# Limit on how many indirect scatters and gathers the GpSimd queue keeps in flight

A Trainium2 kernel in raw Bass, reviewed for correctness before it was run.

## The reference

~~~python
import numpy as np
import jax
import jax.numpy as jnp
def _softmax(x, axis=-1):
    return jax.nn.softmax(x, axis=axis)
def _gelu(x):
    return jax.nn.gelu(x, approximate=True)
def _silu(x):
    return jax.nn.silu(x)
def _sigmoid(x):
    return jax.nn.sigmoid(x)
def _layernorm(x, axis=-1, eps=1e-05):
    m = jnp.mean(x, axis=axis, keepdims=True)
    v = jnp.var(x, axis=axis, keepdims=True)
    return (x - m) / jnp.sqrt(v + eps)
def _scatter_add(tgt, idx, src, axis=0):
    return tgt.at[idx].add(src)
def _segment_sum(src, seg, n):
    return jax.ops.segment_sum(src, seg, n)
kernel_name = 'mk_macaron_d2_jaxref_r8_36fe85'
def setup_inputs(seed: int=0):
    np.random.seed(seed)
    _w = jnp.asarray
    def _L0_attn_setup():
        import jax, jax.numpy as jnp
        import numpy as np
        H = 8
        SPARSITY = 0.1
        key = jax.random.key(seed)
        ks = jax.random.split(key, 16)
        B, S, D = (2, 256, 128)
        g2 = H * H
        std = 0.02
        inp = {'x': jax.random.normal(ks[0], (B, S, D), dtype=jnp.float32), 'Wq': jax.random.normal(ks[1], (D, D)) * std, 'bq': jnp.zeros((D,)), 'Wk': jax.random.normal(ks[2], (D, D)) * std, 'bk': jnp.zeros((D,)), 'Wv': jax.random.normal(ks[3], (D, D)) * std, 'bv': jnp.zeros((D,)), 'Wo': jax.random.normal(ks[4], (D, D)) * std, 'bo': jnp.zeros((D,)), 'Wd': jax.random.normal(ks[5], (g2, g2)) * std, 'bd': jnp.zeros((g2,)), 'Wg': jax.random.normal(ks[6], (g2, D)) * std, 'bg': jnp.zeros((g2,)), 'Wgp': jax.random.normal(ks[7], (D, g2)) * std, 'bgp': jnp.zeros((D,))}
        return inp
    _L0_attn_in = _L0_attn_setup()
    def _L0_ffn_setup():
        import jax, jax.numpy as jnp
        import numpy as np
        ALPHA = 1.702
        LIMIT = 9.0
        TOP_K = 2
        def swiglu(x):
            g, v = (x[..., 0::2], x[..., 1::2])
            g = jnp.clip(g, None, LIMIT)
            v = jnp.clip(v, -LIMIT, LIMIT)
            return g * jax.nn.sigmoid(ALPHA * g) * (v + 1)
        key = jax.random.key(seed)
        ks = jax.random.split(key, 6)
        B, L, D = (2, 256, 128)
        E, F = (8, 256)
        s_gate = 1.0 / np.sqrt(D)
        s1 = 1.0 / np.sqrt(D)
        s2 = 1.0 / np.sqrt(F)
        return {'x': jax.random.normal(ks[0], (B, L, D), dtype=jnp.float32), 'gate_w': jax.random.normal(ks[1], (D, E), dtype=jnp.float32) * s_gate, 'dense_1_w': jax.random.normal(ks[2], (E, 2 * F, D), dtype=jnp.float32) * s1, 'dense_1_b': jnp.zeros((E, 2 * F), dtype=jnp.float32), 'dense_2_w': jax.random.normal(ks[3], (E, D, F), dtype=jnp.float32) * s2, 'dense_2_b': jnp.zeros((E, D), dtype=jnp.float32)}
    _L0_ffn_in = _L0_ffn_setup()
    def _L1_attn_setup():
        import jax, jax.numpy as jnp
        import numpy as np
        D_MODEL = 128
        N_HEADS = 16
        D_KEYS = 64
        D_LLM = 128
        LN_EPS = 1e-12
        key = jax.random.key(seed)
        ks = jax.random.split(key, 14)
        B, L, S = (2, 256, 256)
        AH = N_HEADS * D_KEYS
        w = 0.02
        return {'target_embedding': jax.random.normal(ks[0], (B, L, D_MODEL), jnp.float32), 'source_embedding': jax.random.normal(ks[1], (S, D_LLM), jnp.float32), 'value_embedding': jax.random.normal(ks[2], (S, D_LLM), jnp.float32), 'Wq': jax.random.normal(ks[3], (D_MODEL, AH), jnp.float32) * w, 'bq': jnp.zeros((AH,), jnp.float32), 'Wk': jax.random.normal(ks[4], (D_LLM, AH), jnp.float32) * w, 'bk': jnp.zeros((AH,), jnp.float32), 'Wv': jax.random.normal(ks[5], (D_LLM, AH), jnp.float32) * w, 'bv': jnp.zeros((AH,), jnp.float32), 'Wo': jax.random.normal(ks[6], (AH, D_MODEL), jnp.float32) * w, 'bo': jnp.zeros((D_MODEL,), jnp.float32), 'ln_g': jnp.ones((D_MODEL,), jnp.float32), 'ln_b': jnp.zeros((D_MODEL,), jnp.float32)}
    _L1_attn_in = _L1_attn_setup()
    def _L1_ffn_setup():
        import jax, jax.numpy as jnp
        import numpy as np
        B, S, D, H, E, K = (4, 128, 128, 256, 8, 2)
        key = jax.random.key(seed)
        ks = jax.random.split(key, 5)
        s = 0.02
        return {'x': jax.random.normal(ks[0], (B, S, D), jnp.float32), 'W1': jax.random.normal(ks[1], (E, H, D), jnp.float32) * s, 'b1': jnp.zeros((E, H), jnp.float32), 'W2': jax.random.normal(ks[2], (E, D, H), jnp.float32) * s, 'b2': jnp.zeros((E, D), jnp.float32), 'Wg': jax.random.normal(ks[3], (E, D), jnp.float32) * s, 'bg': jnp.zeros((E,), jnp.float32)}
    _L1_ffn_in = _L1_ffn_setup()
    _d = {'L0_attn_x': _L0_attn_in['x'], 'L0_attn_Wq': _L0_attn_in['Wq'], 'L0_attn_bq': _L0_attn_in['bq'], 'L0_attn_Wk': _L0_attn_in['Wk'], 'L0_attn_bk': _L0_attn_in['bk'], 'L0_attn_Wv': _L0_attn_in['Wv'], 'L0_attn_bv': _L0_attn_in['bv'], 'L0_attn_Wo': _L0_attn_in['Wo'], 'L0_attn_bo': _L0_attn_in['bo'], 'L0_attn_Wd': _L0_attn_in['Wd'], 'L0_attn_bd': _L0_attn_in['bd'], 'L0_attn_Wg': _L0_attn_in['Wg'], 'L0_attn_bg': _L0_attn_in['bg'], 'L0_attn_Wgp': _L0_attn_in['Wgp'], 'L0_attn_bgp': _L0_attn_in['bgp'], 'L0_ffn_gate_w': _L0_ffn_in['gate_w'], 'L0_ffn_dense_1_w': _L0_ffn_in['dense_1_w'], 'L0_ffn_dense_1_b': _L0_ffn_in['dense_1_b'], 'L0_ffn_dense_2_w': _L0_ffn_in['dense_2_w'], 'L0_ffn_dense_2_b': _L0_ffn_in['dense_2_b'], 'L1_attn_source_embedding': _L1_attn_in['source_embedding'], 'L1_attn_value_embedding': _L1_attn_in['value_embedding'], 'L1_attn_Wq': _L1_attn_in['Wq'], 'L1_attn_bq': _L1_attn_in['bq'], 'L1_attn_Wk': _L1_attn_in['Wk'], 'L1_attn_bk': _L1_attn_in['bk'], 'L1_attn_Wv': _L1_attn_in['Wv'], 'L1_attn_bv': _L1_attn_in['bv'], 'L1_attn_Wo': _L1_attn_in['Wo'], 'L1_attn_bo': _L1_attn_in['bo'], 'L1_attn_ln_g': _L1_attn_in['ln_g'], 'L1_attn_ln_b': _L1_attn_in['ln_b'], 'L1_ffn_W1': _L1_ffn_in['W1'], 'L1_ffn_b1': _L1_ffn_in['b1'], 'L1_ffn_W2': _L1_ffn_in['W2'], 'L1_ffn_b2': _L1_ffn_in['b2'], 'L1_ffn_Wg': _L1_ffn_in['Wg'], 'L1_ffn_bg': _L1_ffn_in['bg']}
    _x0 = _d['L0_attn_x']
    _d['L0_attn_x'] = jax.random.normal(jax.random.fold_in(jax.random.key(seed), 1), (8, 256, 128), dtype=_x0.dtype)
    del _x0
    return _d
def reference(L0_attn_x, L0_attn_Wq, L0_attn_bq, L0_attn_Wk, L0_attn_bk, L0_attn_Wv, L0_attn_bv, L0_attn_Wo, L0_attn_bo, L0_attn_Wd, L0_attn_bd, L0_attn_Wg, L0_attn_bg, L0_attn_Wgp, L0_attn_bgp, L0_ffn_gate_w, L0_ffn_dense_1_w, L0_ffn_dense_1_b, L0_ffn_dense_2_w, L0_ffn_dense_2_b, L1_attn_source_embedding, L1_attn_value_embedding, L1_attn_Wq, L1_attn_bq, L1_attn_Wk, L1_attn_bk, L1_attn_Wv, L1_attn_bv, L1_attn_Wo, L1_attn_bo, L1_attn_ln_g, L1_attn_ln_b, L1_ffn_W1, L1_ffn_b1, L1_ffn_W2, L1_ffn_b2, L1_ffn_Wg, L1_ffn_bg):
    def _L0_attn_ref(x, Wq, bq, Wk, bk, Wv, bv, Wo, bo, Wd, bd, Wg, bg, Wgp, bgp):
        import jax, jax.numpy as jnp
        import numpy as np
        H = 8
        SPARSITY = 0.1
        B, S, D = x.shape
        Dh = D // H
        scale = Dh ** (-0.5)
        k = max(int(S * SPARSITY), 1)
        def heads(W, b):
            return (x @ W.T + b).reshape(B, S, H, Dh).transpose(0, 2, 1, 3)
        Q, K, V = (heads(Wq, bq), heads(Wk, bk), heads(Wv, bv))
        scores = jnp.einsum('bhqd,bhkd->bhqk', Q, K) * scale
        thr = jax.lax.top_k(scores, k)[0][..., k - 1:k]
        masked = jnp.where(scores >= thr, scores, -jnp.inf)
        probs = jax.nn.softmax(masked, axis=-1)
        attn = jnp.einsum('bhqk,bhkd->bhqd', probs, V)
        attn = attn.transpose(0, 2, 1, 3).reshape(B, S, D)
        g2 = H * H
        distilled = (attn.reshape(-1, g2) @ Wd.T + bd).reshape(B, S, D)
        gate = jax.nn.sigmoid(x.mean(axis=1) @ Wg.T + bg)
        gate = (gate @ Wgp.T + bgp)[:, None, :]
        mixed = gate * distilled + (1.0 - gate) * attn
        return mixed @ Wo.T + bo
    def _L0_ffn_ref(x, gate_w, dense_1_w, dense_1_b, dense_2_w, dense_2_b):
        import jax, jax.numpy as jnp
        import numpy as np
        ALPHA = 1.702
        LIMIT = 9.0
        TOP_K = 2
        def swiglu(x):
            g, v = (x[..., 0::2], x[..., 1::2])
            g = jnp.clip(g, None, LIMIT)
            v = jnp.clip(v, -LIMIT, LIMIT)
            return g * jax.nn.sigmoid(ALPHA * g) * (v + 1)
        B, L, D = x.shape
        xf = x.reshape(B * L, D)
        gate = xf @ gate_w
        weights, sel = jax.lax.top_k(gate, k=TOP_K)
        weights = jax.nn.softmax(weights, axis=-1)
        h = jnp.einsum('ecd,td->tec', dense_1_w, xf) + dense_1_b[None]
        h = swiglu(h)
        y = jnp.einsum('edf,tef->ted', dense_2_w, h) + dense_2_b[None]
        y_sel = jnp.take_along_axis(y, sel[:, :, None], axis=1)
        out = jnp.einsum('tkd,tk->td', y_sel, weights)
        return out.reshape(B, L, D)
    def _L1_attn_ref(target_embedding, source_embedding, value_embedding, Wq, bq, Wk, bk, Wv, bv, Wo, bo, ln_g, ln_b):
        import jax, jax.numpy as jnp
        import numpy as np
        D_MODEL = 128
        N_HEADS = 16
        D_KEYS = 64
        D_LLM = 128
        LN_EPS = 1e-12
        B, L, _ = target_embedding.shape
        S = source_embedding.shape[0]
        H, E = (N_HEADS, D_KEYS)
        q = (target_embedding @ Wq + bq).reshape(B, L, H, E)
        k = (source_embedding @ Wk + bk).reshape(S, H, E)
        v = (value_embedding @ Wv + bv).reshape(S, H, E)
        eq = jax.nn.elu(q)
        ek = jax.nn.elu(k)
        qn = eq / jnp.linalg.norm(eq, axis=-1, keepdims=True)
        kn = ek / jnp.linalg.norm(ek, axis=-1, keepdims=True)
        scores = jnp.einsum('blhe,she->bhls', qn, kn)
        scale = 1.0 / np.sqrt(E).astype(np.float32)
        A = jax.nn.softmax(scale * scores, axis=-1)
        ctx = jnp.einsum('bhls,she->blhe', A, v).reshape(B, L, H * E)
        h = ctx @ Wo + bo
        x = h + target_embedding
        mu = jnp.mean(x, axis=-1, keepdims=True)
        var = jnp.mean(jnp.square(x - mu), axis=-1, keepdims=True)
        return (x - mu) / jnp.sqrt(var + LN_EPS) * ln_g + ln_b
    def _L1_ffn_ref(x, W1, b1, W2, b2, Wg, bg):
        import jax, jax.numpy as jnp
        import numpy as np
        B, S, D, H, E, K = (4, 128, 128, 256, 8, 2)
        b, s, d = x.shape
        xt = x.reshape(-1, d)
        gate_logits = xt @ Wg.T + bg
        w, idx = jax.lax.top_k(gate_logits, K)
        w = jax.nn.softmax(w, axis=1)
        h = jax.nn.relu(jnp.einsum('td,ehd->eth', xt, W1) + b1[:, None, :])
        y = jnp.einsum('eth,eoh->eto', h, W2) + b2[:, None, :]
        comb = (jax.nn.one_hot(idx, E, dtype=xt.dtype) * w[..., None]).sum(axis=1)
        out = jnp.einsum('eto,te->to', y, comb)
        return out.reshape(b, s, d)
    x = L0_attn_x
    x = x + 0.5 * _L0_ffn_ref(_layernorm(x, axis=-1), L0_ffn_gate_w, L0_ffn_dense_1_w, L0_ffn_dense_1_b, L0_ffn_dense_2_w, L0_ffn_dense_2_b)
    x = x + _L0_attn_ref(_layernorm(x, axis=-1), L0_attn_Wq, L0_attn_bq, L0_attn_Wk, L0_attn_bk, L0_attn_Wv, L0_attn_bv, L0_attn_Wo, L0_attn_bo, L0_attn_Wd, L0_attn_bd, L0_attn_Wg, L0_attn_bg, L0_attn_Wgp, L0_attn_bgp)
    x = x + 0.5 * _L0_ffn_ref(_layernorm(x, axis=-1), L0_ffn_gate_w, L0_ffn_dense_1_w, L0_ffn_dense_1_b, L0_ffn_dense_2_w, L0_ffn_dense_2_b)
    x = x + 0.5 * _L1_ffn_ref(_layernorm(x, axis=-1), L1_ffn_W1, L1_ffn_b1, L1_ffn_W2, L1_ffn_b2, L1_ffn_Wg, L1_ffn_bg)
    x = x + _L1_attn_ref(_layernorm(x, axis=-1), L1_attn_source_embedding, L1_attn_value_embedding, L1_attn_Wq, L1_attn_bq, L1_attn_Wk, L1_attn_bk, L1_attn_Wv, L1_attn_bv, L1_attn_Wo, L1_attn_bo, L1_attn_ln_g, L1_attn_ln_b)
    x = x + 0.5 * _L1_ffn_ref(_layernorm(x, axis=-1), L1_ffn_W1, L1_ffn_b1, L1_ffn_W2, L1_ffn_b2, L1_ffn_Wg, L1_ffn_bg)
    return x
_drawn_inputs = setup_inputs
def setup_inputs(seed=0):
    import zlib
    import numpy as np
    out = dict(_drawn_inputs(seed))
    spreads = {'L0_attn_bq': (0.0, 0.385),
     'L0_attn_bk': (0.0, 2.0),
     'L0_attn_bv': (0.0, 0.1),
     'L0_attn_bo': (0.0, 0.1),
     'L0_attn_bd': (0.0, 0.8),
     'L0_attn_bg': (0.0, 0.8),
     'L0_attn_bgp': (0.0, 0.609),
     'L0_ffn_dense_1_b': (0.0, 0.1),
     'L0_ffn_dense_2_b': (0.0, 0.1),
     'L1_attn_bq': (0.0, 2.0),
     'L1_attn_bk': (0.0, 2.0),
     'L1_attn_bv': (0.0, 0.277),
     'L1_attn_bo': (0.0, 0.1),
     'L1_attn_ln_g': (1.0, 0.2),
     'L1_attn_ln_b': (0.0, 0.1),
     'L1_ffn_b1': (0.0, 0.8),
     'L1_ffn_b2': (0.0, 0.1),
     'L1_ffn_bg': (0.0, 0.1)}
    factors = {'L0_attn_Wd': 8.0,
     'L0_attn_Wg': 34.277,
     'L0_attn_Wgp': 5.929,
     'L1_attn_source_embedding': 64.0,
     'L1_attn_value_embedding': 8.0,
     'L1_attn_Wq': 64.0,
     'L1_attn_Wk': 64.0,
     'L1_attn_Wv': 8.0,
     'L1_ffn_W1': 2.848}
    for name, (base, spread) in spreads.items():
        noise = np.random.default_rng([zlib.crc32(name.encode()), seed]).standard_normal(out[name].shape)
        drawn = base * np.exp(spread * noise) if base else spread * noise
        out[name] = jnp.asarray(drawn.astype(out[name].dtype))
    for name, factor in factors.items():
        out[name] = (out[name] * factor).astype(out[name].dtype)
    return out
~~~

## The kernel before

This version passed the check below.

Parts that the change does not touch are left out, as marked.

~~~python
from contextlib import ExitStack
import numpy as np
import concourse.bass as bass
from concourse import mybir
P = 128
F32 = mybir.dt.float32
BF16 = mybir.dt.bfloat16
U32 = mybir.dt.uint32
ALU = mybir.AluOpType
ACT = mybir.ActivationFunctionType
B, S, D = 8, 256, 128
T = B * S
NT = T // P
CT = 4
CN = CT * P
NC = NT // CT
E = 8
PARTS = 3
ALPHA, LIMIT = 1.702, 9.0
LN_EPS, LN_EPS2 = 1e-5, 1e-12
H0, DH0 = 8, 16
TOPK = max(int(S * 0.1), 1)
ROUNDS = -(-TOPK // 8)
H1, DH1 = 16, 64
FB = H1 // 2
GT = 3 * CT
BS = 256
NBLK = (2 * GT * P - E) // BS + E
CAP = GT * P
AREAS = E * CAP // BS + NBLK - 2 * GT * P // BS
AHEAD_T, AHEAD_F, SLOTS, XSLOTS = 3, 2, 8, 6
GY, YSLOTS = 8, 4
# ... lines 33 to 47 left out
PKB, NB = fields(("identb", P), ("sel", E * P), ("blkT", FB // 2 * P))
def build(nc, packed, packed_b, x_in, out):
    ctx = ExitStack()
    with ctx:
        def sb(name, cols, dt=F32, rows=P):
            return ctx.enter_context(nc.sbuf_tensor(name, [rows, cols], dt))
        def sem(name):
            return ctx.enter_context(nc.semaphore(name))
# ... lines 56 to 60 left out
        bank = [ctx.enter_context(nc.psum_tensor(f"bank{i}", [P, CN], F32)) for i in range(8)]
# ... lines 62 to 79 left out
        SILU_MAX = float(ALPHA * LIMIT / (1.0 + np.exp(-ALPHA * LIMIT)))
        W = {"m0": dict(w1=0, w2=512, b2=768, b1=896, all=900), "m1": dict(w1=0, w2=256, b2=512, b1=640, all=642)}
        tab = {k: nc.dram_tensor(f"tab_{k}", (E * P, W[k]["all"]), F32).ap() for k in W}
        b2d = nc.dram_tensor("b2d", (E, D), F32).ap()
        xsc = nc.dram_tensor("xsc", (AREAS * BS, D), F32).ap()
        ys = nc.dram_tensor("ys", (NBLK * BS, D), F32).ap()
# ... lines 86 to 89 left out
        sgM, vbM, hbM = sb("sgM", 2 * CN), sb("vbM", 2 * CN), sb("hbM", 2 * CN)
        yg = sb("yg", 2 * GY * D)
        xnS = sb("xnS", T)
        b1p = sb("b1p", 4 * E)
# ... lines 94 to 100 left out
        midx = sb("midx", NT * 8, U32)
        idf, eq, O = sb("idf", 2 * NT), sb("eq", 2 * NT * E), sb("O", GT * E, BF16)
        comb, comb2 = [sb(f"comb{n}", CT * E) for n in range(2)], sb("comb2", CT * E)
        pw = [sb(f"pw{n}", 2 * NT) for n in range(2)]
        nb, low, base, cum = sb("nb", E), sb("low", E * E), sb("base", E), sb("cum", E)
        pos, posk, posf = sb("pos", GT * E), sb("posk", 2 * GT * E), sb("posf", 2 * GT)
        posu = [sb(f"posu{n}", 2 * GT, U32) for n in range(2)]
        offs, posg = sb("offs", 4 * E), [sb(f"posg{n}", 2 * GT, U32) for n in range(2)]
        delta, bsum, gd = sb("delta", E), sb("bsum", NBLK), sb("gd", 2 * GT)
        rmap = [sb(f"rmap{n}", NBLK, mybir.dt.int32) for n in range(2)]
        beyond, em = sb("beyond", NBLK * E), sb("em", NBLK)
# ... lines 112 to 121 left out
        VT = qn[:, FB * S:2 * FB * S]
        VO = sb("VO", H1 * 2 * W1)
        sS = sb("sS", 4 * 2 * S)
        AT = [hb, sS]
# ... lines 126 to 157 left out
        R = sems("route", "stats mv veps rstd xn T xnT logits lg top ids dif th pwe pw O")
        M = sems("moe", "rank place off posu map bT bTe h sg vc hb y ye xa x")
        s_sc = sem("s_sc")
        s_xl = [sem(f"s_xl{n}") for n in range(XSLOTS)]
        s_wl = [sem(f"s_wl{n}") for n in range(SLOTS)]
        s_ys = [sem(f"s_ys{n}") for n in range(YSLOTS)]
        s_g = [sem(f"s_g{n}") for n in range(GY)]
        F = sems("all", "comb cT cTe b2 b2x h ev vc hb y x")
        A = sems("a0", "stats mv veps rstd nmr xn T xT q qe k ke V Ve th gp gate S c tk negm e mask p PT pT PV den nrm "
                       "aT aTe ds wo1 mixt o x")
        C = sems("a1", "stats mv veps rstd xn T xT q rr mn ex eq sq ss ln rs qn S e PV den acc "
                       "stats2 mv2 end x VT VTe VO VOe keep")
        ZEROS = (AREAS - E * CAP // BS) * BS * D // P
        ORDER = (0, 1, 2, 3)
# ... lines 172 to 183 left out
        PLACE_PART = 3
        PLACES = 3 * PLACE_PART + 16
        class Sorted:
# ... lines 187 to 202 left out
            def tile(self, t):
                return self.parts[t // CT].tile(t % CT)
# ... lines 205 to 224 left out
        PARTS_ = sorted([u.m for u in (D0, D1, D2, D3)] + [m for g in (S0, S1, S2, S3) for m in g.parts], key=lambda m: m.q)
# ... lines 226 to 236 left out
        def pe_T(e, m):
            e.wait_ge(R["xn"], m.q + 1)
            after(e, R["xnT"], m.q)
            for t in range(CT):
                i = e.transpose(m.T[:, t * P:t * P + P], xnS[:, m.tile(t)], cst("ident"))
            i.then_inc(R["T"], 1)
        def pe_logits(e, m):
# ... lines 244 to 247 left out
            for t in range(CT):
                i = e.matmul(m.of(m.logits, E)[:, t * E:t * E + E], xnT[:, m.tile(t)], cst(m.k + "_gw"), start=True, stop=True)
# ... lines 250 to 397 left out
        LEAD, S_FIRST = 3, 5
# ... lines 399 to 541 left out
        BLOCKS = FB * (NC + 1)
        PAIRS = FB * NC
# ... lines 544 to 555 left out
        FIRST = -4
# ... lines 557 to 562 left out
        LATE_XN = 3 * FB + 2
        LAST_LOGITS, LAST_RANK = 3 * FB + 3, 3 * FB + 4
# ... lines 565 to 796 left out
        def act_xn(e, m):
            e.wait_ge(R["rstd"], m.q + 1)
            after(e, s_sc, 16 * 2 * GT * m.scattered)
            r = rstdM[m.q % 4]
            for t in range(CT):
                i = e.activation(xnS[:, m.tile(t)], x[:, m.tile(t)], ACT.Identity, bias=r[:, CT + t:CT + t + 1], scale=r[:, t:t + 1])
# ... lines 803 to 861 left out
        def act_block_store(e, g, n):
            b = g.first + n
            e.wait_ge(M["ye"], b + 1)
            if n == 0:
                after(e, M["x"], GT * g.i)
            e.dma_start(ys[n * BS:(n + 1) * BS, :].rearrange("(p t) d -> p (t d)", p=P),
                        ysb[b % YSLOTS][:, :]).then_inc(s_ys[b % YSLOTS], 16)
# ... lines 869 to 1191 left out
        def stats_steps(e, m):
# ... lines 1193 to 1198 left out
            elif m.stage == 2:
                e.wait_ge(M["x"], GT * S1.i + S1.order.index(m.c * CT + CT - 1) + 1)
            else:
                e.wait_ge(C["x"], ORDER.index(m.c) + 1)
            for t in range(CT):
                i = e.bn_stats(statsM[m.q % 4][:, 6 * t:6 * t + 6], x[:, m.tile(t)])
# ... lines 1205 to 1219 left out
        def dve_xn(e, m):
            e.wait_ge(R["rstd"], m.q + 1)
            for t in range(CT):
                i = e.tensor_scalar(xnS[:, m.tile(t)], x[:, m.tile(t)], mvM[m.q % 4][:, 2 * t:2 * t + 1],
# ... lines 1224 to 1295 left out
        def place_part_steps(e, m):
# ... lines 1297 to 1309 left out
            to = slice(m.slot * CT, m.slot * CT + CT)
            e.tensor_reduce(three(posf[:, :], GT)[:, :, to], posk[:, 0:2 * CT * E].rearrange("p (j t e) -> p j t e", j=2, e=E),
                            axis=mybir.AxisListType.X, op=ALU.add).then_inc(M["place"], 1)
            yield
            e.wait_ge(M["place"], done + 3)
            e.tensor_copy(three(posu[g.p][:, :], GT)[:, :, to], three(posf[:, :], GT)[:, :, to]).then_inc(M["posu"], 1)
        def dve_place_part(e, m):
            for _ in place_part_steps(e, m):
                pass
        def place_end_steps(e, g):
# ... lines 1320 to 1364 left out
            for j in range(2):
                i = e.tensor_tensor(three(posk[:, j * GT * E:(j + 1) * GT * E], E), three(eq[:, j * NT * E:j * NT * E + GT * E], E),
                                    rows_of(delta[:, :], GT, E), ALU.mult)
            i.then_inc(M["place"], 1)
            yield
# ... lines 1370 to 1436 left out
        def combine_steps(e, g, ts):
            for t in ts:
                y, m = t % GY * 2 * D, g.order[t]
                e.wait_ge(s_g[t % GY], 32 * (g.i * (2 if t % GY < GT - GY else 1) + t // GY + 1))
                e.scalar_tensor_tensor(out=x[:, g.tile(m)], in0=yg[:, y:y + D], scalar=pw[g.p][:, m:m + 1],
                                       in1=x[:, g.tile(m)], op0=ALU.mult, op1=ALU.add).then_inc(M["xa"], 1)
            for t in ts:
                y, m = t % GY * 2 * D + D, g.order[t]
                yield
                e.wait_ge(M["xa"], GT * g.i + t + 1)
                e.scalar_tensor_tensor(out=x[:, g.tile(m)], in0=yg[:, y:y + D],
                                       scalar=pw[g.p][:, NT + m:NT + m + 1], in1=x[:, g.tile(m)],
# ... lines 1449 to 1517 left out
        TK = 2 * (2 * ROUNDS - 1)
# ... lines 1519 to 1547 left out
        def a0_nrm_steps(e, b, g):
            W = DH0 + 1
# ... lines 1550 to 1576 left out
        def dve_beside_s0(e, n):
# ... lines 1578 to 1582 left out
            if n == NBLK - 3:
                dve_a0_norm(e, 1)
        COMBINE_A0 = {5 + 2 * t: t for t in range(GT)}
        def a0_steps(e, a):
            b, r = a // 8, a % 8
# ... lines 1588 to 1626 left out
        def dve_a1_norm(e, c):
            if c == 0:
                e.wait_ge(F["x"], D2.x0 + E)
            else:
                e.wait_ge(M["x"], GT * S2.i + CT * c)
            for t in range(CT):
                i = e.bn_stats(stats[:, 6 * t:6 * t + 6], x[:, tile(ORDER[c], t)])
# ... lines 1634 to 1665 left out
            after(e, C["acc"], n - 1)
            e.reciprocal(rden1[:, n % 2 * 2:n % 2 * 2 + 2], bank[n % 2][:, D:2 * W1:W1]).then_inc(C["den"], 1)
            if beside:
                next(beside, None)
            if g % FB == 0 and u < 2:
                e.wait_ge(C["keep"], c + 1)
            e.wait_ge(C["den"], n + 1)
            for j in range(2):
                q = slice((2 * qq + j) * P, (2 * qq + j + 1) * P)
                i = e.scalar_tensor_tensor(out=zacc[c % 2][:, q], in0=bank[n % 2][:, j * W1:j * W1 + D],
                                           scalar=rden1[:, n % 2 * 2 + j:n % 2 * 2 + j + 1], in1=zacc[c % 2][:, q],
                                           op0=ALU.mult, op1=ALU.add)
                if beside and j == 0:
                    next(beside, None)
            i.then_inc(C["acc"], 1)
            if beside:
                next(beside, None)
        def dve_a1_tail(e, c):
            e.wait_ge(C["acc"], 2 * H1 * (c + 1))
            for t in range(CT):
                i = e.bn_stats(stats2[:, 6 * t:6 * t + 6], zacc[c % 2][:, t * P:t * P + P])
            i.then_inc(C["stats2"], 1)
            e.wait_ge(C["stats2"], c + 1)
            after(e, C["x"], c)
            for t in range(CT):
                i = e.bn_aggr(mv2[:, 2 * t:2 * t + 2], stats2[:, 6 * t:6 * t + 6])
            i.then_inc(C["mv2"], 1)
        def dve_a1_end(e, c):
            z = zacc[c % 2]
            e.wait_ge(C["end"], 3 * c + 2)
            for t in range(CT):
                i = e.scalar_tensor_tensor(out=z[:, t * P:t * P + P], in0=z[:, t * P:t * P + P], scalar=mv2[:, 2 * t:2 * t + 1],
                                           in1=cst("a1_g"), op0=ALU.subtract, op1=ALU.mult)
            i.then_inc(C["end"], 1)
            e.wait_ge(C["end"], 3 * c + 3)
            for t in range(CT):
                to = x[:, tile(ORDER[c], t)]
                i = e.scalar_tensor_tensor(out=to, in0=z[:, t * P:t * P + P], scalar=rstd2[:, t:t + 1], in1=to,
                                           op0=ALU.mult, op1=ALU.add)
            i.then_inc(C["x"], 1)
        def dve_a1_key(e, j):
            if key_step(j, 1):
                dve_a1_elu(e, key_step(j, 1))
            if key_step(j, 0):
                dve_a1_min(e, key_step(j, 0))
            if key_step(j, 2):
                dve_a1_qn(e, key_step(j, 2))
        def a1_steps(e, p, ends):
            if p in LOGITS_A1:
                yield from top2_steps(e, S3.parts[LOGITS_A1[p]])
                yield
            if p in CHOICE_A1:
                for k, _ in enumerate(choice_steps(e, S3.parts[CHOICE_A1[p]])):
                    yield
                    if k == 2:
                        for _ in range(CT):
                            yield
            if p in RANK_A1:
                yield from place_part_steps(e, S3.parts[RANK_A1[p]])
                yield
            if p >= LAST_RANK:
                for _ in ends:
                    yield
        def dve_a1_step(e, p, ends=None):
            c, f = p // FB, p % FB
            small = a1_steps(e, p, ends)
            if at_step(p, 3):
                dve_a1_elu(e, at_step(p, 3))
            if p > 0 and f == 0:
                dve_a1_tail(e, c - 1)
            if p in STATS_A1:
                dve_stats(e, S3.parts[STATS_A1[p]])
            if p >= 0 and f == 3 and c + 1 < NC:
                dve_a1_xn(e, c + 1)
            if p in COMBINE_A1:
                dve_combine(e, S2, COMBINE_A1[p])
            if at_step(p, 2):
                dve_a1_qn(e, at_step(p, 2))
            if p >= 0:
                dve_a1_acc(e, p, 0, small)
                dve_a1_acc(e, p, 1, small)
            if at_step(p, 4):
                dve_a1_min(e, at_step(p, 4))
            if p in END_A1:
                dve_a1_end(e, c - 1)
            if p >= 0 and f == 2 and c + 1 < NC:
                dve_a1_norm(e, c + 1)
            if p >= 0:
                dve_a1_acc(e, p, 2, small)
                dve_a1_acc(e, p, 3, small)
            if p < LAST_RANK:
                for _ in small:
                    pass
            if p in END_A1 and END_A1[p] == 2:
                dve_stats(e, S3.parts[2])
        def dve_beside_s1(e, n):
            if n == 2:
                dve_a0_x(e, B - 1)
                dve_stats(e, D1.m)
            elif n == 8:
                dve_top2(e, D1.m)
            elif n == 10:
                dve_choice(e, D1.m)
                dve_comb(e, D1)
            elif n == 14:
                dve_b2(e, D1)
        COMBINE_D1 = {5: (0,), 6: (1,), 7: (2,), 8: (3,), 9: (4,), 10: (5,), 11: (6,), 12: (7,), 15: (8, 9, 10, 11)}
        def dve_beside_d1(e, j):
            p1, p2, p3 = S2.parts
            if j == 12:
                dve_top2(e, p1)
            elif j == 13:
                dve_stats(e, D2.m)
            elif j == 14:
                dve_place_part(e, p1)
            if j in COMBINE_D1:
                dve_combine(e, S1, COMBINE_D1[j])
            if j == 8:
                dve_stats(e, p1)
            elif j == 12:
                dve_choice(e, p1)
            elif j == 15:
                dve_stats(e, p2)
        def dve_beside_d2(e, j):
            p1, p2, p3 = S2.parts
            if j == 0:
                dve_stats(e, p3)
                dve_top2(e, D2.m)
            elif j == 2:
                dve_choice(e, D2.m)
            elif j == 3:
                dve_top2(e, p2)
                dve_comb(e, D2)
            elif j == 4:
                dve_choice(e, p2)
                dve_place_part(e, p2)
            elif j == 7:
                dve_top2(e, p3)
            elif j == 8:
                dve_choice(e, p3)
            elif j == 9:
                dve_place_part(e, p3)
                dve_place_end(e, S2)
            elif j == 12:
                dve_b2(e, D2)
        def dve_beside_s2(e, n):
            if 1 <= n < FB + 3:
                dve_a1_key(e, n - 1)
            if n == 1:
                dve_a1_norm(e, 0)
            elif n == NBLK - 8:
                dve_a1_xn(e, 0)
            elif n >= NBLK - 4 and n < NBLK - 1:
                dve_a1_step(e, n - NBLK)
        def dve_beside_s3(e, n):
            if n == 0:
                dve_a1_tail(e, NC - 1)
            elif n == 1:
                dve_a1_end(e, NC - 1)
            elif n == 2:
                dve_stats(e, D3.m)
            elif n == 8:
                dve_top2(e, D3.m)
            elif n == 10:
                dve_choice(e, D3.m)
                dve_comb(e, D3)
            elif n == 15:
                dve_b2(e, D3)
        COMBINE_D3 = {7: (0,), 9: (1,), 11: (2, 3), 13: (4,), 15: (5,), 17: (6, 7), 19: (8, 9, 10, 11)}
        def dve_beside_d3(e, j):
            if j in COMBINE_D3:
                for t in COMBINE_D3[j]:
                    dve_combine(e, S3, (t,))
        def vector_program(e):
            dve_setup(e)
            dve_stats(e, D0.m)
            dve_xn(e, D0.m)
            dve_stats(e, S0.parts[0])
            dve_dense(e, D0, dve_beside_d0)
            dve_blocks(e, S0, dve_beside_s0)
            dve_a0(e)
            dve_blocks(e, S1, dve_beside_s1)
            dve_dense(e, D1, dve_beside_d1)
            dve_dense(e, D2, dve_beside_d2)
            dve_blocks(e, S2, dve_beside_s2)
            ends = place_end_steps(e, S3)
            for p in range(-1, PAIRS):
                dve_a1_step(e, p, ends)
            for _ in ends:
                pass
            dve_blocks(e, S3, dve_beside_s3)
            dve_dense(e, D3, dve_beside_d3)
        def pool_rstd(e, m):
            r = rstdM[m.q % 4]
            e.wait_ge(R["mv"], m.q + 1)
            e.tensor_tensor(r[:, 0:CT], r[:, CT:], mhalf[:, :], ALU.pow).then_inc(R["veps"], 1)
            e.wait_ge(R["veps"], m.q + 1)
            e.tensor_tensor(r[:, CT:], mvM[m.q % 4][:, 0:2 * CT:2], r[:, 0:CT], ALU.mult).then_inc(R["rstd"], 1)
        def at(pos_, t, k):
            return bass.IndirectOffsetOnAxis(ap=pos_[:, k * GT + t:k * GT + t + 1], axis=0)
        def pool_scatter(e, g, lo=0, hi=2 * GT, beat=None):
            if lo == 0:
                after(e, M["bT"], NBLK * g.i)
            for i in range(lo, hi):
                t, k = i // 2, i % 2
                if g is S0 and t % CT == 0 and k == 0:
                    e.wait_ge(s_fill[t // CT], 16 if t // CT < 2 else 32)
                e.wait_ge(M["posu"], g.parts[t // CT].nth_posu)
                if beat and k == 0:
                    beat(e, t)
                e.indirect_dma_start(xsc[:, :], at(posu[g.p], t, k), xnS[:, g.tile(t)], None).then_inc(s_sc, 16)
        def pool_gather(e, g, lo=0, hi=2 * GT, beat=None):
            if lo == 0:
                e.wait_ge(M["posu"], g.posg_done())
                for n in range(YSLOTS):
                    e.wait_ge(s_ys[n], 16 * ((g.first + NBLK + YSLOTS - 1 - n) // YSLOTS))
            for i in range(lo, hi):
                t, k = i // 2, i % 2
                if k == 0:
                    after(e, M["x"], GT * g.i + max(t - GY + 1, 0))
                    if beat:
                        beat(e, t)
                y = (t % GY * 2 + k) * D
                e.indirect_dma_start(yg[:, y:y + D], None, ys[:, :], at(posg[g.p], g.order[t], k)).then_inc(s_g[t % GY], 16)
        def pool_a0_rstd(e, b):
            e.wait_ge(A["mv"], b + 1)
            e.tensor_scalar(rstd[:, CT:CT + 2], mv[:, 1:4:2], LN_EPS, None, ALU.add).then_inc(A["veps"], 1)
            e.wait_ge(A["veps"], b + 1)
            e.tensor_tensor(rstd[:, 0:2], rstd[:, CT:CT + 2], mhalf[:, 0:2], ALU.pow).then_inc(A["rstd"], 1)
            e.wait_ge(A["rstd"], b + 1)
            e.tensor_tensor(rstd[:, 2:4], mv[:, 0:4:2], rstd[:, 0:2], ALU.mult).then_inc(A["nmr"], 1)
            e.wait_ge(A["nmr"], 2 * b + 1)
            e.tensor_scalar(rstd[:, 2:4], rstd[:, 2:4], -1.0, None, ALU.mult).then_inc(A["nmr"], 1)
        def pool_a0_negm(e, a):
            m = m8s[:, a % 4 * 16 * ROUNDS:(a % 4 + 1) * 16 * ROUNDS].rearrange("p (n k) -> p n k", n=2)
            e.wait_ge(A["tk"], a * TK + 2)
            after(e, A["e"], a - 1)
            e.tensor_scalar(negm[:, a % 2 * 2:a % 2 * 2 + 2], m[:, :, 0], -DH0 ** -0.5, None, ALU.mult).then_inc(A["negm"], 1)
        def pool_a0(e):
            for a in range(8 * B):
                b, r = a // 8, a % 8
                if b > 0 and b + 1 < B and r == 0:
                    pool_a0_rstd(e, b + 1)
                if a in NORM_A0:
                    pool_rstd(e, S1.parts[NORM_A0[a]])
                pool_a0_negm(e, a)
                if a < 8 * B - 1:
                    any_select(e, a)
                if a == 0:
                    pool_a0_rstd(e, 1)
                elif a <= 2:
                    pool_gather(e, S0, 2 * a - 2, 2 * a)
                elif a <= 2 * GT - 2:
                    pool_gather(e, S0, a + 1, a + 2)
                if a in SCATTER_A0:
                    pool_scatter(e, S1, *SCATTER_A0[a])
        def pool_a1_rstd(e, c):
            e.wait_ge(C["mv"], c + 1)
            e.tensor_scalar(rstd[:, CT:2 * CT], mv[:, 1:2 * CT:2], LN_EPS, None, ALU.add).then_inc(C["veps"], 1)
            e.wait_ge(C["veps"], c + 1)
            e.tensor_tensor(rstd[:, 0:CT], rstd[:, CT:2 * CT], mhalf[:, 0:CT], ALU.pow).then_inc(C["rstd"], 1)
        def row(name):
            return cst(name, 0, D).unsqueeze(1).to_broadcast([P, CT, D])
        def rows4(a):
            return a.rearrange("p (q d) -> p q d", q=CT)
        def pool_a1_keep(e, c):
            e.wait_ge(C["xn"], c + 1)
            after(e, C["x"], c - 1)
            e.tensor_tensor(rows4(zacc[c % 2][:, :]), rows4(xn[:, :]), row("a1_bo"), ALU.add)
            to = rows4(x[:, chunk(ORDER[c])])
            e.tensor_tensor(to, to, row("a1_b"), ALU.add).then_inc(C["keep"], 1)
        def pool_a1_end(e, c):
            e.wait_ge(C["mv2"], c + 1)
            after(e, C["x"], c)
            e.tensor_scalar(rstd2[:, CT:2 * CT], mv2[:, 1:2 * CT:2], LN_EPS2, None, ALU.add).then_inc(C["end"], 1)
            e.wait_ge(C["end"], 3 * c + 1)
            e.tensor_tensor(rstd2[:, 0:CT], rstd2[:, CT:2 * CT], mhalf[:, 0:CT], ALU.pow).then_inc(C["end"], 1)
        def beat_d1(e, t):
            e.wait_ge(F["h"], D1.j0 + t + 1)
        def beat_first_pairs(e, t):
            after(e, C["PV"], 2 * t)
        def beat_d3(e, t):
            e.wait_ge(F["h"], D3.j0 + min(t + 2, 2 * E))
        def gpsimd_program(e):
            e.memset(qn[:, 0:ZEROS], 0.0).then_inc(s_zero, 1)
            e.wait_ge(s_mhalf, 1)
            for m in [D0.m] + S0.parts:
                pool_rstd(e, m)
            pool_scatter(e, S0)
            pool_a0_rstd(e, 0)
            pool_a0(e)
            pool_scatter(e, S1, SCATTERED_A0)
            pool_rstd(e, D1.m)
            pool_gather(e, S1, 0, 14, beat_d1)
            pool_rstd(e, S2.parts[0])
            pool_gather(e, S1, 14, beat=beat_d1)
            pool_rstd(e, D2.m)
            pool_scatter(e, S2, 0, 4)
            pool_rstd(e, S2.parts[1])
            pool_scatter(e, S2, 4, 7)
            pool_rstd(e, S2.parts[2])
            pool_scatter(e, S2, 7)
            pool_a1_rstd(e, 0)
            pool_a1_keep(e, 0)
            pool_gather(e, S2, 0, 2 * CT, beat_first_pairs)
            pool_a1_rstd(e, 1)
            pool_gather(e, S2, 2 * CT, beat=beat_first_pairs)
            pool_a1_keep(e, 1)
            pool_a1_end(e, 0)
            pool_a1_rstd(e, 2)
            pool_a1_keep(e, 2)
            pool_rstd(e, S3.parts[0])
            pool_a1_end(e, 1)
            pool_scatter(e, S3, 0, 2 * CT)
            pool_a1_rstd(e, 3)
            pool_a1_keep(e, 3)
            pool_rstd(e, S3.parts[1])
            pool_a1_end(e, 2)
            pool_rstd(e, S3.parts[2])
            pool_scatter(e, S3, 2 * CT)
            pool_a1_end(e, NC - 1)
            pool_rstd(e, D3.m)
            pool_gather(e, S3, beat=beat_d3)
        block = ctx.enter_context(nc.Block())
        xv = x_in.rearrange("b (t p) d -> p (b t) d", p=P)
        outv = out.rearrange("b (t p) d -> p (b t) d", p=P)
        def load_w(e, k, load, row):
            n = load - SLOTS
            for g in (S0, S1, S2, S3):
                if 0 <= n - g.w0 < NBLK:
                    e.wait_ge(M["ye"], g.first + n - g.w0 + 1)
            for u in (D0, D1, D2, D3):
                if 0 <= n - u.w0 < E:
                    e.wait_ge(F["y"], u.x0 + n - u.w0 + 1)
            e.dma_start(ws[load % SLOTS][:, 0:W[k]["all"]], tab[k][row, :]).then_inc(s_wl[load % SLOTS], 16)
        def rows_at(e, g, n):
            return xsc[bass.ds(e.value_load(rmap[g.p][0:1, n:n + 1], min_val=0, max_val=(AREAS - 1) * BS), BS), :]
        def load_x_block(e, g, n, rows):
            b = g.first + n
            after(e, M["bT"], b - XSLOTS + 1)
            e.dma_start(xb[b % XSLOTS][:, :], rows.rearrange("(p t) d -> p (t d)", p=P)).then_inc(s_xl[b % XSLOTS], 16)
        FIRST_X = 4
        def sync_blocks(e, g):
            e.wait_ge(M["map"], 2 * g.i + 2)
            if g is S3:
                e.wait_ge(s_sc, 16 * 2 * GT * (g.i + 1))
            for n in range(NBLK):
                if g is S3:
                    load_x_block(e, g, n, rows_at(e, g, n))
                load_w(e, g.k, g.w0 + n, bass.ds(e.value_load(emap[g.p][0:1, n:n + 1], min_val=0, max_val=(E - 1) * P), P))
                if g is S3:
                    continue
                if n == FIRST_X - 1:
                    first = [rows_at(e, g, k) for k in range(FIRST_X)]
                    e.wait_ge(s_sc, 16 * 2 * GT * (g.i + 1))
                    for k in range(FIRST_X):
                        load_x_block(e, g, k, first[k])
                elif n >= FIRST_X:
                    load_x_block(e, g, n, rows_at(e, g, n))
        def sync_dense(e, u):
            for n in range(E):
                load_w(e, u.k, u.w0 + n, slice(n * P, n * P + P))
        @block.sync
        def _(e):
            e.dma_start(pk[0][:, :], packed[0]).then_inc(s_ld[0], 16)
            def load_x(n, a, b):
                e.dma_start(x[:, a * D:b * D].rearrange("p (t d) -> p t d", d=D), xv[:, a:b, :]).then_inc(s_x0[n], 16)
            def load_first(n):
                a = n * (N1 // 4)
                for k in range(2):
                    w = ws[D0.w0 + 2 * n + k]
                    e.dma_start(w[:, 0:512], packed[1][:, a + 512 * k:a + 512 * k + 512]).then_inc(s_wl[2 * n + k], 16)
                    e.dma_start(w[:, 512:768], packed[1][:, a + 1024 + 256 * k:a + 1280 + 256 * k]).then_inc(s_wl[2 * n + k], 16)
            load_x(0, 0, CT)
            load_first(0)
            load_x(1, CT, NT)
            for n in range(1, 4):
                load_first(n)
            e.wait_ge(s_zero, 1)
            areas = xsc[0:E * CAP, :].rearrange("(e c p r) d -> c p e (r d)", e=E, c=PARTS, p=P)
            def fill(c):
                e.dma_start(areas[c], qn[:, 0:CN].unsqueeze(1).to_broadcast([P, E, CN])).then_inc(s_fill[c], 16)
            fill(0)
            t0 = tab["m0"].rearrange("(e p) c -> p e c", p=P)
            for n in range(4):
                a = n * (N1 // 4)
                e.dma_start(t0[:, 2 * n:2 * n + 2, 0:512],
                            packed[1][:, a:a + 1024].rearrange("p (e c) -> p e c", e=2)).then_inc(s_tab["m0"], 16)
                e.dma_start(t0[:, 2 * n:2 * n + 2, 512:768],
                            packed[1][:, a + 1024:a + 1536].rearrange("p (e c) -> p e c", e=2)).then_inc(s_tab["m0"], 16)
            fill(1)
            fill(2)
            e.dma_start(xsc[E * CAP:AREAS * BS, :].rearrange("(p r) d -> p (r d)", p=P), qn[:, 0:ZEROS]).then_inc(s_fill[2], 16)
            e.wait_ge(s_setup, 1)
            e.dma_start(b2d[:, :], b2s["m0"][:, :]).then_inc(s_b2d, 16)
            e.dma_start(t0[:, :, 896:900], b1p[:, :].rearrange("p (e c) -> p e c", e=E)).then_inc(s_tab["m0"], 16)
            e.wait_ge(s_b2d, 16)
            e.dma_start(t0[:, :, 768:896], b2d.unsqueeze(0).to_broadcast([P, E, D])).then_inc(s_tab["m0"], 16)
            e.wait_ge(s_tab["m0"], 16 * 10)
            e.dma_start(pk[2][:, :], packed[2]).then_inc(s_ld[2], 16)
            sync_blocks(e, S0)
            e.wait_ge(A["S"], scores(8))
            e.dma_start(pk[3][:, :], packed[3][:, 0:E]).then_inc(s_ld[3], 16)
            e.dma_start(pk[4][:, :], packed[4]).then_inc(s_ld[4], 16)
            lo, hi = PK4["a1_bv"]
            e.dma_start(bvc[:, :], packed[4][0:1, lo:hi].rearrange("o (f p) -> p (o f)", p=P),
                        allow_slow_non_contiguous=True).then_inc(s_ld[4], 16)
            e.wait_ge(A["S"], scores(30))
            t1 = tab["m1"].rearrange("(e p) c -> p e c", p=P)
            for name, a, b in (("m1_w1", 0, 256), ("m1_w2", 256, 512), ("m1_b1", 640, 642)):
                lo, hi = PK3[name]
                e.dma_start(t1[:, :, a:b], packed[3][:, lo:hi].rearrange("p (e c) -> p e c", e=E)).then_inc(s_tab["m1"], 16)
            lo, hi = PK3["m1_b2"]
            e.dma_start(t1[:, :, 512:640], packed[3][0:E, lo:hi].unsqueeze(0).to_broadcast([P, E, D])).then_inc(s_tab["m1"], 16)
            e.dma_start(b2s["m1"][:, :], packed[3][0:E, lo:hi]).then_inc(s_tab["m1"], 16)
            lo, hi = PK3["m1_gb"]
            e.dma_start(gbr[:, :], packed[3][0:E, lo:hi].rearrange("e o -> o e").to_broadcast([P, E]),
                        allow_slow_non_contiguous=True).then_inc(s_tab["m1"], 16)
            sync_blocks(e, S1)
            sync_dense(e, D1)
            e.wait_ge(s_tab["m1"], 16 * 6)
            sync_dense(e, D2)
            sync_blocks(e, S2)
            sync_blocks(e, S3)
            sync_dense(e, D3)
            def store(t, n):
                e.wait_ge(M["x"], GT * S3.i + t + n)
                a = S3.parts[t // CT].c * CT + t % CT
                e.dma_start(outv[:, a:a + n, :], x[:, a * P:(a + n) * P].rearrange("p (t d) -> p t d", d=D)).then_inc(s_out, 16)
# ... lines 2095 to 2121 left out
def kernel(**inputs):
# ... lines 2123 to 2177 left out
    def arg(name, a):
        arrays[name] = np.ascontiguousarray(a)
        return nc.dram_tensor(name, a.shape, mybir.dt.from_np(a.dtype), kind="ExternalInput").ap()
# ... lines 2181 to 2184 left out
    out = nc.dram_tensor("out", (B, S, D), F32, kind="ExternalOutput").ap()
# ... lines 2186 to 2189 left out
~~~

## The change

The GpSimd queue issues 24 indirect scatters and 24 indirect gathers for each of the four sorted groups. The change caps the number outstanding at three of each kind, through `FLIGHT_S` and `FLIGHT_G`. Before each DMA the engine waits until the DMA three places earlier has landed. It uses the existing semaphores `s_sc` and `s_g`, so no new storage or semaphore is needed.

~~~diff
--- before.py
+++ after.py
@@ -1862,8 +1862,16 @@
             e.wait_ge(R["veps"], m.q + 1)
             e.tensor_tensor(r[:, CT:], mvM[m.q % 4][:, 0:2 * CT:2], r[:, 0:CT], ALU.mult).then_inc(R["rstd"], 1)
         def at(pos_, t, k):
             return bass.IndirectOffsetOnAxis(ap=pos_[:, k * GT + t:k * GT + t + 1], axis=0)
+        FLIGHT_S, FLIGHT_G = 3, 3
+        def scatters_landed(e, g, i):
+            after(e, s_sc, 16 * (2 * GT * g.i + i))
+        def gather_landed(e, g, i):
+            if i >= 0:
+                t, k = i // 2, i % 2
+                uses = g.i * (2 if t % GY < GT - GY else 1) + t // GY
+                e.wait_ge(s_g[t % GY], 16 * (2 * uses + k + 1))
         def pool_scatter(e, g, lo=0, hi=2 * GT, beat=None):
             if lo == 0:
                 after(e, M["bT"], NBLK * g.i)
             for i in range(lo, hi):
@@ -1872,8 +1880,9 @@
                     e.wait_ge(s_fill[t // CT], 16 if t // CT < 2 else 32)
                 e.wait_ge(M["posu"], g.parts[t // CT].nth_posu)
                 if beat and k == 0:
                     beat(e, t)
+                scatters_landed(e, g, i + 1 - FLIGHT_S)
                 e.indirect_dma_start(xsc[:, :], at(posu[g.p], t, k), xnS[:, g.tile(t)], None).then_inc(s_sc, 16)
         def pool_gather(e, g, lo=0, hi=2 * GT, beat=None):
             if lo == 0:
                 e.wait_ge(M["posu"], g.posg_done())
@@ -1885,8 +1894,9 @@
                     after(e, M["x"], GT * g.i + max(t - GY + 1, 0))
                     if beat:
                         beat(e, t)
                 y = (t % GY * 2 + k) * D
+                gather_landed(e, g, i - FLIGHT_G)
                 e.indirect_dma_start(yg[:, y:y + D], None, ys[:, :], at(posg[g.p], g.order[t], k)).then_inc(s_g[t % GY], 16)
         def pool_a0_rstd(e, b):
             e.wait_ge(A["mv"], b + 1)
             e.tensor_scalar(rstd[:, CT:CT + 2], mv[:, 1:4:2], LN_EPS, None, ALU.add).then_inc(A["veps"], 1)
~~~

## The check

The check is the build for the chip, then a run in the instruction-level simulator with its race detector on. The run must end, and the outputs must be finite and agree with the reference within bounds. The ways it can end:

A. it passes
B. a data race: two accesses to the same memory (SBUF, PSUM or DRAM) that nothing orders, a PSUM bank conflict among them
C. a semaphore race: a wait that different increments can meet, or an increment or clear that is not ordered with a wait and can change what the wait sees
D. deadlock or hang: instructions wait on each other for ever, whether the build finds the cycle, the simulator stops, or the run times out
E. NaN or inf turns up in an output or on the way
F. wrong values: finite, but they differ from the reference by more than the check allows
G. a read of memory that was never written or still holds another tile's data, or an access out of bounds
H. the build refuses the kernel: no space, an operand or instruction that the hardware rules do not allow, or a check of the builder such as low-precision accumulation
I. the chip stops the program with an error

## The review, before the run

The change only adds waits on the GpSimd engine. It moves no data, changes no address and adds no increment. The risks are therefore a wait that can never be met, a wrong count, or a wait whose meaning is ambiguous.

**Deadlock.** Scatter `i` of group `g` waits for `16 * (2 * GT * g.i + i - 2)`. At that point `24 * g.i + i` scatters have been issued, so the target is always at least two DMAs below what is issued. For S0 the target is at most zero for `i` = 0, 1, 2. `after` is called elsewhere with zero and negative counts (`after(e, A["e"], a - 1)`), so those are evidently skipped. Gather `i` waits for gather `i - 3`, already issued by the same engine. An issued DMA needs nothing more from GpSimd to land, so no cycle arises.

**Gather counts.** With `GT` = 12 and `GY` = 8, slots 0–3 serve two tiles per group and slots 4–7 serve one. `uses = g.i * (2 if t % GY < GT - GY else 1) + t // GY` matches the count in `combine_steps`. For `k` = 1 the target is `32 * (uses + 1)`, equal to the combine's. For `k` = 0 it is `32 * uses + 16`. The split calls in `pool_a0` (0–2, 2–4, then one at a time up to 24) pass global indices, so the helper sees the right `i`.

**Data ordering.**
- `xsc` is still read only after `e.wait_ge(s_sc, 16 * 2 * GT * (g.i + 1))`, the whole group.
- `yg` is still read only after a multiple of 32 on `s_g`, both halves of the tile.
- Reuse of `yg` is still held by `after(e, M["x"], ...)`.
- Reuse of `xnS` is still held by the whole-group wait in `act_xn`.

Extra waits cannot remove any of these orderings, so values, NaN and uninitialised reads are as before.

**Which increments meet the new waits.** This is the place that deserves the least trust.

All scatters increment the one `s_sc`. In S0, scatter 3 waits for `s_sc >= 16`. Scatters 0, 1 and 2 are then all issued, so up to 48 counts are pending. Nothing orders their completions.

The Trainium skill's DMA page says a DMA's 16 counts come from engines that finish independently. It adds that two in-flight DMAs sharing a semaphore can meet an intermediate threshold with counts from the later one. The 16 may therefore come from a mixture of scatters 0, 1 and 2. The same holds for each later `i` in the group: for S1, `i` = 3 waits for 400 with 432 issued.

The gathers have the same fault on every even item. Gather 3 waits for item 0, that is `s_g[0] >= 16`, while gathers 0 and 1 both increment `s_g[0]` and both are in flight. Gather 19 waits for item 16, `s_g[0] >= 48`, with item 17 pending up to 64. Only the `k` = 1 targets cover everything issued on their semaphore.

The DMA waits visible in the old code take a total, and nothing further is issued on that semaphore until the counted DMAs have landed. Examples are 16 × 24 per group on `s_sc`, 32 per tile on `s_g`, 160 on `s_tab["m0"]`, and separate semaphores per slot for `s_xl`, `s_wl` and `s_ys`. The new waits break that discipline.

No data access relies on the new thresholds, so the outputs would stay right. A race detector that checks waits would still object to a threshold that several unordered DMAs can reach. It would meet `s_sc` first, in S0's scatters. The version passes only if the detector treats DMAs of one GpSimd queue as completing in order. The skill denies that ordering for the hardware.

**Build.** The helpers use ordinary `wait_ge` and integer arithmetic. No operand shape or memory allocation changes.

Chances: A 19%, B 3%, C 73%, D 2%, E 0.5%, F 0.5%, G 0.5%, H 1%, I 0.5%.

Forecast: C

## The result

The version failed with a semaphore race.

~~~text
SemaphoreRace: Pool (I-2486) waits for semaphore $151 s_sc >= 16, which can be met by Pool (I-2474) (incremented it to 16) and also by Pool (I-2482) (incremented it to 48): on hardware the wait may pass after either.
~~~

## The repair

A later version passed the same check. Against the failing version:

~~~diff
--- before.py
+++ after.py
@@ -1857,51 +1857,50 @@
             dve_dense(e, D3, dve_beside_d3)
         def pool_rstd(e, m):
             r = rstdM[m.q % 4]
             e.wait_ge(R["mv"], m.q + 1)
             e.tensor_tensor(r[:, 0:CT], r[:, CT:], mhalf[:, :], ALU.pow).then_inc(R["veps"], 1)
             e.wait_ge(R["veps"], m.q + 1)
             e.tensor_tensor(r[:, CT:], mvM[m.q % 4][:, 0:2 * CT:2], r[:, 0:CT], ALU.mult).then_inc(R["rstd"], 1)
         def at(pos_, t, k):
             return bass.IndirectOffsetOnAxis(ap=pos_[:, k * GT + t:k * GT + t + 1], axis=0)
-        FLIGHT_S, FLIGHT_G = 3, 3
         def scatters_landed(e, g, i):
             after(e, s_sc, 16 * (2 * GT * g.i + i))
         def gather_landed(e, g, i):
             if i >= 0:
                 t, k = i // 2, i % 2
                 uses = g.i * (2 if t % GY < GT - GY else 1) + t // GY
                 e.wait_ge(s_g[t % GY], 16 * (2 * uses + k + 1))
         def pool_scatter(e, g, lo=0, hi=2 * GT, beat=None):
             if lo == 0:
                 after(e, M["bT"], NBLK * g.i)
             for i in range(lo, hi):
                 t, k = i // 2, i % 2
                 if g is S0 and t % CT == 0 and k == 0:
                     e.wait_ge(s_fill[t // CT], 16 if t // CT < 2 else 32)
                 e.wait_ge(M["posu"], g.parts[t // CT].nth_posu)
                 if beat and k == 0:
                     beat(e, t)
-                scatters_landed(e, g, i + 1 - FLIGHT_S)
+                scatters_landed(e, g, i)
                 e.indirect_dma_start(xsc[:, :], at(posu[g.p], t, k), xnS[:, g.tile(t)], None).then_inc(s_sc, 16)
         def pool_gather(e, g, lo=0, hi=2 * GT, beat=None):
             if lo == 0:
                 e.wait_ge(M["posu"], g.posg_done())
                 for n in range(YSLOTS):
                     e.wait_ge(s_ys[n], 16 * ((g.first + NBLK + YSLOTS - 1 - n) // YSLOTS))
             for i in range(lo, hi):
                 t, k = i // 2, i % 2
                 if k == 0:
                     after(e, M["x"], GT * g.i + max(t - GY + 1, 0))
                     if beat:
                         beat(e, t)
                 y = (t % GY * 2 + k) * D
-                gather_landed(e, g, i - FLIGHT_G)
+                gather_landed(e, g, i - 1)
                 e.indirect_dma_start(yg[:, y:y + D], None, ys[:, :], at(posg[g.p], g.order[t], k)).then_inc(s_g[t % GY], 16)
         def pool_a0_rstd(e, b):
             e.wait_ge(A["mv"], b + 1)
             e.tensor_scalar(rstd[:, CT:CT + 2], mv[:, 1:4:2], LN_EPS, None, ALU.add).then_inc(A["veps"], 1)
             e.wait_ge(A["veps"], b + 1)
             e.tensor_tensor(rstd[:, 0:2], rstd[:, CT:CT + 2], mhalf[:, 0:2], ALU.pow).then_inc(A["rstd"], 1)
             e.wait_ge(A["rstd"], b + 1)
             e.tensor_tensor(rstd[:, 2:4], mv[:, 0:4:2], rstd[:, 0:2], ALU.mult).then_inc(A["nmr"], 1)
             e.wait_ge(A["nmr"], 2 * b + 1)
~~~

## Which parts matter

Each of these was run through the same check:

- only the part of the repair at lines 1884 to 1884 (from `scatters_landed(e, g, i + 1 - FLIGHT_S)`) of the failing version: failed with a semaphore race ("SemaphoreRace: Pool (I-2652) waits for semaphore $170 s_g0 >= 16, which can be met by Pool (I-2632) (incremented it to 16) and also by Pool (I-2635) (incremented it to 32): on hardware the wait may pass after either.")
- only the part of the repair at lines 1898 to 1898 (from `gather_landed(e, g, i - FLIGHT_G)`) of the failing version: failed with a semaphore race, as before
- the repair without its part at lines 1866 to 1866 (from `FLIGHT_S, FLIGHT_G = 3, 3`) of the failing version: passed the check

## Why

The failing lines are the two new throttling waits:

- `scatters_landed(e, g, i + 1 - FLIGHT_S)`
- `gather_landed(e, g, i - FLIGHT_G)`

Each, at some of its trips, asks a shared DMA semaphore for a value below the total of the DMAs already issued on it.

**Scatters.** Every scatter does `.then_inc(s_sc, 16)`, and the new wait is `after(e, s_sc, 16 * (2 * GT * g.i + i))`, called with `i - 2`. For S0 the targets at trips 0, 1 and 2 are -32, -16 and 0. Trip 3 is the first with a positive target, 16. Scatters 0, 1 and 2 have been issued by then, and they take the semaphore to 16, 32 and 48.

The message names the first and the last of these numbers. A wait for `s_sc >= 16` can be met by the DMA that "incremented it to 16", which is scatter 0, and by the one that "incremented it to 48", which is scatter 2. Both come from Pool, but nothing orders their completions. If counts from scatters 1 and 2 arrive before all of scatter 0's, the semaphore reaches 16 and the wait passes while scatter 0 is still in flight. So the wait does not prove that the DMA three places back has landed.

**Gathers.** Both gathers of a tile increment `s_g[t % GY]`. Gather 3 waits for item 0, `s_g[0] >= 16`, while gathers 0 and 1 are both issued on that semaphore and bring it to 16 and 32. With only the scatter line repaired, the check reports this: `s_g0 >= 16`, met by increments to 16 and to 32. Gather 4 waits for item 1 at 32, which is everything issued on `s_g[0]`, so that wait is sound. By count, the unsound ones are those whose awaited item has `k` = 0.

**The repair.**

- `scatters_landed(e, g, i)` waits for `16 * (24 * g.i + i)`. That is the total of all scatters issued so far, so no later DMA can supply part of the count.
- `gather_landed(e, g, i - 1)` waits for the gather just before. If that is a `k` = 0 item, its partner has not been issued yet. If it is a `k` = 1 item, the target covers both. Either way the target equals everything issued on that semaphore.
- Across groups, the last gather of a group is covered by `after(e, M["x"], ...)` at `k == 0`. The combines that raise `M["x"]` wait for the full `s_g` count.

The part runs decide which lines matter. The scatter line alone still fails, on the gathers. The gather line alone still fails, on the scatters. Both are needed. Deleting `FLIGHT_S, FLIGHT_G = 3, 3` is cleanup, since the repair without that deletion passed.

This cures the ambiguity rather than hiding it from the checker. The price is depth: at most one scatter is outstanding, and within a group one gather, instead of three. One way to keep three in flight would be one semaphore per in-flight place, for example three used in turn (not run).

The evidence does not settle how many later waits in the failing version would also have been reported, because each printed result gives a single wait. It also does not say why the message names the increment to 48 and not the one to 32.

## On a chip

The Trainium skill's page on DMA bandwidth and descriptors says that when two DMAs in flight share a semaphore, a wait can pass on counts from the later one before the earlier has landed, so on a chip these waits could pass early and would not guarantee that the named DMA is done. In the printed code no data access depends on the new waits, since `xsc` and `yg` are read only after full totals (`16 * 2 * GT * (g.i + 1)` on `s_sc`, a multiple of 32 on `s_g`). Whether anything else relied on the cap of three is not shown.

## The review in hindsight

The review forecast C and was right, including the place. The step that decided it was comparing each new target with what had already been issued on the same semaphore: "In S0, scatter 3 waits for `s_sc >= 16`. Scatters 0, 1 and 2 are then all issued, so up to 48 counts are pending." Those are the 16 and 48 of the message.

It also said the check would meet `s_sc` first and that gather 3 had the same fault on `s_g[0]`. The run with only the scatter line repaired confirmed the second point with 16 and 32. Its statement that only the `k` = 1 gather targets cover everything issued holds by count for the failing version; in the repaired form the `k` = 0 targets do too, because the partner has not been issued yet.

Its remaining doubt was whether the checker treats DMAs issued from one queue as completing in order. The result shows that it does not.

## What to carry to other kernels

When a change adds a wait that limits how many DMAs are in flight, compare its target with the total already issued on that semaphore. If the target is lower and those DMAs may still be in flight, a later DMA can supply the counts, and issuing all of them from one engine does not order their completions. Waiting for everything issued so far, or giving each in-flight place its own semaphore, are two ways to change this; make the same comparison again for the new targets. Check every semaphore that the throttle touches, because repairing one here only uncovered the same fault on the other.
